# A change to a kernel

A Trainium2 kernel in Tile for eight cores. Each change is traced through the code before it is run; then its result is given, and at the end why.

## The inputs

From the reference program:

~~~python
kernel_name = 'mk_prb_d1_jaxref_r8_554655'
~~~

The reference program's inputs, by name, type and shape, before any split over the cores:

~~~text
L0_attn_hidden_states: bfloat16 [4, 512, 256]
L0_attn_Wi: bfloat16 [256, 256]
L0_attn_Wf: bfloat16 [256, 256]
L0_attn_Wg: bfloat16 [256, 256]
L0_attn_Wo: bfloat16 [256, 256]
L0_attn_gnorm_w: bfloat16 [256]
L0_ffn_w_router: bfloat16 [256, 128]
L0_ffn_w_gate: bfloat16 [256, 1024]
L0_ffn_w_up: bfloat16 [256, 1024]
L0_ffn_w_down: bfloat16 [128, 256]
L0_ffn_amplitudes: bfloat16 [128, 8, 2]
L0_ffn_expert_scale: bfloat16 [128]
L0_ffn_shared_w_gate: bfloat16 [256, 256]
L0_ffn_shared_w_up: bfloat16 [256, 256]
L0_ffn_shared_w_down: bfloat16 [256, 256]
~~~

## The kernel

This version passes the check below.

~~~python
from concourse import mybir, bass
from concourse.masks import make_identity
from concourse.replica_groups import logical_to_physical_core_id, get_dma_mask_from_physical, CoreAddress
F32 = mybir.dt.float32
BF = mybir.dt.bfloat16
ACT = mybir.ActivationFunctionType
OP = mybir.AluOpType
ET = mybir.EngineType
MARK = -float(2 ** 100)
def input_shard_spec():
    return {"L0_attn_hidden_states": (("core_a", "core_b"), "hbm", None)}
def route(arm, frm, to):
    base = arm.logical - arm.logical % 8
    src = logical_to_physical_core_id(base + frm, arm.node_id_4)
    dst = logical_to_physical_core_id(base + to, arm.node_id_4)
    a = CoreAddress.from_physical(dst)
    return a.pnc, a.rid, get_dma_mask_from_physical(src, dst)
def kernel(tc, ins, outs):
    nc = tc.nc
    x_d = ins["L0_attn_hidden_states"]
    out = outs[0]
    H, E, K, I = 256, 128, 8, 128
    V, A, P, G = nc.vector, nc.scalar, nc.tensor, nc.gpsimd
    with (
        tc.sbuf_pool(name="sb", bufs=1) as sb,
        tc.psum_pool(name="pm", bufs=1) as pm,
        tc.manual_schedule(engines={ET.PE, ET.DVE, ET.Activation, ET.Pool, ET.SP}),
    ):
        def T(name, shape, dt=BF):
            return sb.tile(shape, dt, name=name)
        def PS(bank, shape, dt=F32):
            return pm.tile(shape, dt, name="mm", offset=bank * 2048)
        carry = T("carry", [128, 2])
        every = [T(f"every{j}", [128, 8, H]) for j in range(2)]
        x = T("x", [128, 2, H])
        wr = T("wr", [128, 2, E])
        wf = T("wf", [128, 2, H])
        wi = T("wi", [128, 2, H])
        wg = T("wg", [128, 2, H])
        wo = T("wo", [128, 2, H])
        gn = T("gn", [128, 2])
        amp = T("amp", [128, K, 2])
        esc = T("esc", [128, 1])
        wgate = T("wgate", [128, 2, K * I])
        wup = T("wup", [128, 2, K * I])
        wdn = T("wdn", [128, H])
        sg = T("sg", [128, 2, 2 * I])
        su = T("su", [128, 2, 2 * I])
        sd = T("sd", [128, 2, H])
        def kp(ap):
            return ap.rearrange("(c p) n -> p c n", p=128)
        for j in range(2):
            nc.sync.dma_start(out=x[:, j, :], in_=x_d[0, j * 128:(j + 1) * 128, :])
        nc.sync.dma_start(out=wr[:], in_=kp(ins["L0_ffn_w_router"][:, :]))
        nc.sync.dma_start(out=wf[:], in_=kp(ins["L0_attn_Wf"][:, :]))
        nc.sync.dma_start(out=wi[:], in_=kp(ins["L0_attn_Wi"][:, :]))
        nc.sync.dma_start(out=wg[:], in_=kp(ins["L0_attn_Wg"][:, :]))
        nc.sync.dma_start(out=wo[:], in_=kp(ins["L0_attn_Wo"][:, :]))
        for n in range(2):
            s = slice(n * 512, (n + 1) * 512)
            nc.sync.dma_start(out=wgate[:, :, s], in_=kp(ins["L0_ffn_w_gate"][:, s]))
            nc.sync.dma_start(out=wup[:, :, s], in_=kp(ins["L0_ffn_w_up"][:, s]))
            if n == 0:
                nc.sync.dma_start(out=esc[:], in_=ins["L0_ffn_expert_scale"][:].rearrange("(p o) -> p o", o=1))
        nc.sync.dma_start(out=sg[:], in_=kp(ins["L0_ffn_shared_w_gate"][:, :]))
        nc.sync.dma_start(out=su[:], in_=kp(ins["L0_ffn_shared_w_up"][:, :]))
        nc.sync.dma_start(out=sd[:], in_=kp(ins["L0_ffn_shared_w_down"][:, :]))
        nc.sync.dma_start(out=wdn[:], in_=ins["L0_ffn_w_down"][:, :])
        ident = T("ident", [128, 128])
        ones = T("ones", [128, 128])
        mhalf = T("mhalf", [128, 2], F32)
        warm = T("warm", [128, 1], F32)
        zc = T("zc", [128, 2, E + 4], F32)
        o = T("o", [128, 2, 256])
        V.memset(ones[:], 1.0)
        V.memset(warm[:], 0.0)
        V.memset(mhalf[:], -0.5)
        V.memset(zc[:, :, E:], 3.0e38)
        V.memset(o[:, :, 255:256], 0.0)
        make_identity(nc, ident[:])
        A.activation(out=warm[:], in_=warm[:], func=ACT.Exp)
        wps = PS(0, [128, 128])
        def dummy(n):
            for _ in range(n):
                P.matmul(wps[:], lhsT=ones[:], rhs=ones[:], start=True, stop=True)
        dummy(18)
        with tc.collective(
            replica_groups=[list(range(8))],
            shared_outs=[carry[:], every[0][:, 1:8, :], every[1][:, 1:8, :]],
            sems=7,
        ) as cc:
            G.dma_start(out=gn[:], in_=ins["L0_attn_gnorm_w"][:].rearrange("(c p) -> p c", p=128))
            G.dma_start(out=amp[:], in_=ins["L0_ffn_amplitudes"][:, :, :])
            pid = V.partition_id()
            par = pid % 2
            st = T("st", [128, 2, 6], F32)
            mv = T("mv", [128, 2, 2], F32)
            vare = T("vare", [128, 2], F32)
            rstd = T("rstd", [128, 2], F32)
            negm = T("negm", [128, 2], F32)
            xn = T("xn", [128, 2, H])
            xT = T("xT", [128, 2, 256])
            xnT = T("xnT", [128, 2, 256])
            sbc = T("sbc", [128, E], F32)
            rep = T("rep", [128, 2, E + 4], F32)
            top = T("top", [128, 2, 8], F32)
            nb = T("nb", [128, 2], F32)
            zs = T("zs", [128, 2], F32)
            ws = T("ws", [128, 2], F32)
            ex = T("ex", [128, 2, E], F32)
            wsel = T("wsel", [128, 2, E])
            den = T("den", [128, 2], F32)
            rden = T("rden", [128, 2], F32)
            V.bn_stats(out=st[:, 0, :], in_=x[:, 0, :])
            V.bn_aggr(out=mv[:, 0, :], in_=st[:, 0, :])
            V.bn_stats(out=st[:, 1, :], in_=x[:, 1, :])
            V.tensor_scalar(out=vare[:, 0:1], in0=mv[:, 0, 1:2], scalar1=1e-5, scalar2=None, op0=OP.add)
            V.bn_aggr(out=mv[:, 1, :], in_=st[:, 1, :])
            V.tensor_scalar(out=negm[:, 0:1], in0=mv[:, 0, 0:1], scalar1=-1.0, scalar2=None, op0=OP.mult)
            V.tensor_scalar(out=vare[:, 1:2], in0=mv[:, 1, 1:2], scalar1=1e-5, scalar2=None, op0=OP.add)
            V.tensor_scalar(out=negm[:, 1:2], in0=mv[:, 1, 0:1], scalar1=-1.0, scalar2=None, op0=OP.mult)
            for j in range(2):
                G.tensor_tensor(out=rstd[:, j:j + 1], in0=vare[:, j:j + 1], in1=mhalf[:, 0:1], op=OP.pow)
            gnf = T("gnf", [128, 2], F32)
            G.tensor_scalar(out=gnf[:], in0=gn[:], scalar1=-0.25, scalar2=1.0, op0=OP.mult, op1=OP.mult)
            def wtrans(w, nm, bank):
                wT = T(nm, [128, 2, H])
                p = PS(bank, [128, 2, H], BF)
                for c in range(2):
                    for r in range(2):
                        P.transpose(p[:, c, r * 128:(r + 1) * 128], w[:, r, c * 128:(c + 1) * 128], ident[:])
                return wT, p
            def xn_tile(j, bank):
                p = PS(bank, [128, 2, 128], BF)
                V.tensor_scalar(out=xn[:, j, :], in0=x[:, j, :], scalar1=negm[:, j:j + 1], scalar2=rstd[:, j:j + 1], op0=OP.add, op1=OP.mult)
                for c in range(2):
                    P.transpose(p[:, c, :], xn[:, j, c * 128:(c + 1) * 128], ident[:])
                return p
            xtp = [PS(1 + k, [128, 2, 128], BF) for k in range(2)]
            for j in range(2):
                for c in range(2):
                    P.transpose(xtp[j][:, c, :], x[:, j, c * 128:(c + 1) * 128], ident[:])
                A.copy(out=xT[:, :, j * 128:(j + 1) * 128], in_=xtp[j][:])
            dummy(2)
            sp = PS(3, [128, E])
            for c in range(2):
                P.matmul(sp[:], lhsT=ones[:], rhs=wr[:, c, :], start=c == 0, stop=c == 1)
            A.copy(out=sbc[:], in_=sp[:])
            zp = PS(4, [128, 2, E])
            for j in range(2):
                for c in range(2):
                    P.matmul(zp[:, j, :], lhsT=xT[:, c, j * 128:(j + 1) * 128], rhs=wr[:, c, :], start=c == 0, stop=c == 1)
            wfT, wfp = wtrans(wf, "wfT", 5)
            A.copy(out=wfT[:], in_=wfp[:])
            xnp0 = xn_tile(0, 6)
            V.scalar_tensor_tensor(out=zc[:, 0, 0:E], in0=sbc[:], scalar=negm[:, 0:1], in1=zp[:, 0, :], op0=OP.mult, op1=OP.add)
            wiT, wip = wtrans(wi, "wiT", 7)
            A.copy(out=wiT[:], in_=wip[:])
            xnp1 = xn_tile(1, 1)
            V.tensor_copy(out=xnT[:, :, 0:128], in_=xnp0[:])
            V.scalar_tensor_tensor(out=zc[:, 1, 0:E], in0=sbc[:], scalar=negm[:, 1:2], in1=zp[:, 1, :], op0=OP.mult, op1=OP.add)
            V.tensor_copy(out=xnT[:, :, 128:256], in_=xnp1[:])
            wgT, wgp = wtrans(wg, "wgT", 2)
            A.copy(out=wgT[:], in_=wgp[:])
            woT, wop = wtrans(wo, "woT", 3)
            for j in range(2):
                V.max(out=top[:, j, :], in_=zc[:, j, :])
            V.match_replace(out=rep[:, 0, :], in_to_replace=top[:, 0, :], in_values=zc[:, 0, :], imm_value=MARK)
            V.scalar_tensor_tensor(out=nb[:], in0=top[:, :, 4], scalar=-1.0, in1=rstd[:], op0=OP.mult, op1=OP.mult)
            V.match_replace(out=rep[:, 1, :], in_to_replace=top[:, 1, :], in_values=zc[:, 1, :], imm_value=MARK)
            for c in range(2):
                V.tensor_scalar(out=woT[:, c, :], in0=wop[:, c, :], scalar1=gnf[:, c:c + 1], scalar2=None, op0=OP.mult)
            tt = [T(f"tt{m}", [128, 2, 256], F32) for m in range(2)]
            gt = T("gt", [128, 2, 256], F32)
            si = T("si", [128, 2, 256], F32)
            nv = T("nv", [128, 2, 256], F32)
            o2 = T("o2", [128, 2, 256])
            ut = T("ut", [128, 2, 256])
            sgg = T("sgg", [128, 2, 256])
            def proj_half(p, q, wT, m):
                for c in range(2):
                    P.matmul(p[:, q, :], lhsT=wT[:, c, m * 128:(m + 1) * 128], rhs=xnT[:, c, :], start=c == 0, stop=c == 1)
            fi = [PS(4 + k, [128, 2, 256]) for k in range(2)]
            for m in range(2):
                proj_half(fi[m], 0, wfT, m)
                proj_half(fi[m], 1, wiT, m)
            sq = T("sq", [128, K, 2], F32)
            pp = T("pp", [128, K], F32)
            ps4 = T("ps4", [128, 4], F32)
            ps2 = T("ps2", [128, 2], F32)
            ps1 = T("ps1", [128, 1], F32)
            pr = T("pr", [128, 1], F32)
            mixf = T("mixf", [128, K], F32)
            mix = T("mix", [128, K])
            G.tensor_tensor(out=sq[:], in0=amp[:], in1=amp[:], op=OP.mult)
            G.tensor_tensor(out=pp[:], in0=sq[:, :, 0], in1=sq[:, :, 1], op=OP.add)
            G.tensor_tensor(out=ps4[:], in0=pp[:, 0:4], in1=pp[:, 4:8], op=OP.add)
            G.tensor_tensor(out=ps2[:], in0=ps4[:, 0:2], in1=ps4[:, 2:4], op=OP.add)
            G.tensor_tensor(out=ps1[:], in0=ps2[:, 0:1], in1=ps2[:, 1:2], op=OP.add)
            G.tensor_scalar(out=ps1[:], in0=ps1[:], scalar1=1e-8, scalar2=1.0, op0=OP.add, op1=OP.mult)
            def gates(m):
                A.activation(out=tt[m][:], in_=fi[m][:], func=ACT.Tanh, scale=0.5)
                G.tensor_scalar(out=gt[:, m, :], in0=tt[m][:, 0, :], scalar1=0.5, scalar2=0.5, op0=OP.mult, op1=OP.add)
                V.scalar_tensor_tensor(out=si[:, m, :], in0=tt[m][:, 1, :], scalar=1.0, in1=fi[m][:, 1, :], op0=OP.add, op1=OP.mult)
                V.scalar_tensor_tensor(out=nv[:, m, :], in0=tt[m][:, 0, :], scalar=1.0, in1=si[:, m, :], op0=OP.subtract, op1=OP.mult)
            gates(0)
            gates(1)
            V.reciprocal(out=pr[:], in_=ps1[:])
            G.tensor_tensor(out=mixf[:], in0=pp[:], in1=esc[:].to_broadcast([128, K]), op=OP.mult)
            G.tensor_scalar(out=mix[:], in0=mixf[:], scalar1=pr[:, 0:1], scalar2=1.0, op0=OP.mult, op1=OP.mult)
            for j in range(2):
                A.activation(out=ex[:, j, :], in_=zc[:, j, 0:E], func=ACT.Exp, scale=rstd[:, j:j + 1], bias=nb[:, j:j + 1], accum_out=zs[:, j:j + 1])
            for j in range(2):
                V.scalar_tensor_tensor(out=wsel[:, j, :], in0=rep[:, j, 0:E], scalar=MARK, in1=ex[:, j, :], op0=OP.is_equal, op1=OP.mult, accum_out=ws[:, j:j + 1])
            A.activation(out=warm[:], in_=warm[:], func=ACT.Silu)
            with tc.If(par == 0):
                for m in range(2):
                    V.tensor_tensor_scan(out=o[:, m, :], data0=gt[:, m, :], data1=nv[:, m, :], initial=0.0, op0=OP.mult, op1=OP.add)
            V.scalar_tensor_tensor(out=den[:], in0=zs[:], scalar=1e-8, in1=ws[:], op0=OP.mult, op1=OP.add)
            V.reciprocal(out=rden[:], in_=den[:])
            for arm in tc.SwitchCoreId([ET.Pool], n=128):
                r = arm.logical % 8
                if r % 2 == 0:
                    pnc, rid, mask = route(arm, r, r + 1)
                    for m in range(2):
                        cc.remote_dma(carry[:, m:m + 1], o[:, m, 255:256], remote_sem=cc.sems[m], pid=pnc, routing_id=rid, dma_engine_mask=mask)
                else:
                    for m in range(2):
                        cc.wait_inc(cc.sems[m], bin(route(arm, r - 1, r)[2]).count("1"), acquire=[carry[:, m:m + 1]])
            def gate_up(j, n, bg, bu):
                tj = slice(j * 128, (j + 1) * 128)
                s = slice(n * 512, (n + 1) * 512)
                g, u = PS(bg, [128, 512]), PS(bu, [128, 512])
                for c in range(2):
                    P.matmul(g[:], lhsT=xnT[:, c, tj], rhs=wgate[:, c, s], start=c == 0, stop=c == 1)
                for c in range(2):
                    P.matmul(u[:], lhsT=xnT[:, c, tj], rhs=wup[:, c, s], start=c == 0, stop=c == 1)
                return g, u
            def mm_gu(p, w, j, n):
                for c in range(2):
                    P.matmul(p[:], lhsT=xnT[:, c, j * 128:(j + 1) * 128], rhs=w[:, c, n * 512:(n + 1) * 512], start=c == 0, stop=c == 1)
            def act(nm, g):
                sgt = T("sgt" + nm, [128, 512])
                A.activation(out=sgt[:], in_=g[:], func=ACT.Silu)
                return sgt
            def mul(nm, sgt, u):
                bas = T("bas" + nm, [128, 4, 128])
                V.tensor_tensor(out=bas[:].rearrange("p a b -> p (a b)"), in0=sgt[:], in1=u[:], op=OP.mult)
                return bas
            def mul_c(nm, sgt, u, j):
                bas = T("bas" + nm, [128, 4, 128])
                for k in range(4):
                    V.scalar_tensor_tensor(out=bas[:, k, :], in0=u[:, k * 128:(k + 1) * 128], scalar=cj[:, j, 4 + k:5 + k],
                                           in1=sgt[:, k * 128:(k + 1) * 128], op0=OP.mult, op1=OP.mult)
                return bas
            tjs = [slice(j * 128, (j + 1) * 128) for j in range(2)]
            rs = T("rs", [128, 2], F32)
            rse = T("rse", [128, 2], F32)
            mT = T("mT", [128, 2, 128])
            shg = T("shg", [128, 2, 256])
            hT = T("hT", [128, 2, 256])
            apx = T("apx", [128, 2, H], F32)
            ub1 = T("ub1", [128, 512])
            wselT = T("wselT", [128, 2, 128])
            cj = T("cj", [128, 2, K], F32)
            diag = {}
            def mk_diag(j, n):
                diag[j, n] = T(f"diag{j}{n}", [128, 4, 128])
                G.affine_select(out=diag[j, n][:], in_=cj[:, j, n * 4:n * 4 + 4].unsqueeze(2).to_broadcast([128, 4, 128]),
                                compare_op=OP.is_equal, fill=0.0, base=0, pattern=[[0, 4], [-1, 128]], channel_multiplier=1)
            g00, u00 = gate_up(0, 0, 0, 1)
            g01, u01 = gate_up(0, 1, 6, 7)
            gp = PS(2, [128, 2, 256])
            for m in range(2):
                proj_half(gp, m, wgT, m)
            g10, u10 = PS(4, [128, 512]), PS(5, [128, 512])
            mm_gu(g10, wgate, 1, 0)
            wtp = PS(3, [128, 2, 128], BF)
            for j in range(2):
                P.transpose(wtp[:, j, :], wsel[:, j, :], ident[:])
            A.copy(out=wselT[:], in_=wtp[:])
            mm_gu(u10, wup, 1, 0)
            cp = PS(3, [128, 2, K])
            for j in range(2):
                P.matmul(cp[:, j, :], lhsT=wselT[:, j, :], rhs=mix[:], start=True, stop=True)
            V.tensor_tensor(out=cj[:], in0=cp[:], in1=rden[:].unsqueeze(2).to_broadcast([128, 2, K]), op=OP.mult)
            for j, n in ((0, 0), (0, 1), (1, 0)):
                mk_diag(j, n)
            sgt00 = act("00", g00)
            sgt01 = act("01", g01)
            bas00 = mul("00", sgt00, u00)
            A.activation(out=sgg[:], in_=gp[:], func=ACT.Silu)
            sgt10 = act("10", g10)
            g11, u11 = PS(0, [128, 512]), PS(6, [128, 512])
            mm_gu(g11, wgate, 1, 1)
            hg, hu = PS(3, [128, 2, 256]), PS(2, [128, 2, 256])
            for m in range(2):
                proj_half(hg, m, sg, m)
            A.activation(out=shg[:], in_=hg[:], func=ACT.Silu)
            with tc.If(par == 1):
                init = T("init", [128, 2], F32)
                V.tensor_copy(out=init[:], in_=carry[:])
                for m in range(2):
                    V.tensor_tensor_scan(out=o[:, m, :], data0=gt[:, m, :], data1=nv[:, m, :], initial=init[:, m:m + 1], op0=OP.mult, op1=OP.add)
            for c in range(2):
                A.activation(out=o2[:, c, :], in_=o[:, c, :], func=ACT.Square)
            for j in range(2):
                G.tensor_tensor(out=ut[:, :, tjs[j]], in0=o[:, :, tjs[j]], in1=sgg[:, :, tjs[j]], op=OP.mult)
            mm_gu(u11, wup, 1, 1)
            for m in range(2):
                proj_half(hu, m, su, m)
            sgt11 = act("11", g11)
            A.copy(out=ub1[:], in_=u11[:])
            bas01 = mul("01", sgt01, u01)
            mps = [PS(1, [128, 128]), PS(6, [128, 128])]
            fs = [PS(4, [128, H]), PS(0, [128, H])]
            rp = PS(3, [128, 2])
            aps = PS(7, [128, 2, H])
            def combo(j, n, b):
                for k in range(4):
                    P.matmul(mps[j][:], lhsT=b[:, k, :], rhs=diag[j, n][:, k, :], start=(n == 0 and k == 0), stop=(n == 1 and k == 3))
            def p_ap(j):
                for c in range(2):
                    P.matmul(aps[:, j, :], lhsT=ut[:, c, tjs[j]], rhs=woT[:, c, :], start=c == 0, stop=c == 1)
            def p_sd(j, last):
                for c in range(2):
                    P.matmul(fs[j][:], lhsT=hT[:, c, tjs[j]], rhs=sd[:, c, :], start=False, stop=last and c == 1)
            def h_mul(j):
                V.tensor_tensor(out=hT[:, :, tjs[j]], in0=shg[:, :, tjs[j]], in1=hu[:, :, tjs[j]], op=OP.mult)
            P.matmul(fs[0][:], lhsT=ident[:], rhs=x[:, 0, :], start=True, stop=False)
            combo(0, 0, bas00)
            for j in range(2):
                for c in range(2):
                    P.matmul(rp[:, j:j + 1], lhsT=o2[:, c, tjs[j]], rhs=ones[:, 0:1], start=c == 0, stop=c == 1)
            V.tensor_scalar(out=rse[:], in0=rp[:], scalar1=0.0625 / H, scalar2=1e-5, op0=OP.mult, op1=OP.add)
            G.tensor_tensor(out=rs[:], in0=rse[:], in1=mhalf[:], op=OP.pow)
            mk_diag(1, 1)
            combo(0, 1, bas01)
            A.copy(out=mT[:, 0, :], in_=mps[0][:])
            h_mul(0)
            p_ap(0)
            p_ap(1)
            p_sd(0, False)
            P.matmul(fs[1][:], lhsT=ident[:], rhs=x[:, 1, :], start=True, stop=False)
            P.matmul(fs[0][:], lhsT=mT[:, 0, :], rhs=wdn[:], start=False, stop=True)
            for j in range(2):
                A.activation(out=apx[:, j, :], in_=aps[:, j, :], func=ACT.Copy, scale=rs[:, j:j + 1])
            bas10 = mul("10", sgt10, u10)
            bas11 = mul("11", sgt11, ub1)
            h_mul(1)
            combo(1, 0, bas10)
            combo(1, 1, bas11)
            A.copy(out=mT[:, 1, :], in_=mps[1][:])
            p_sd(1, False)
            P.matmul(fs[1][:], lhsT=mT[:, 1, :], rhs=wdn[:], start=False, stop=True)
            fins = [every[j][:, 0, :] for j in range(2)]
            for j in range(2):
                V.tensor_tensor(out=fins[j], in0=apx[:, j, :], in1=fs[j][:], op=OP.add)
            def tot(arm, ranks):
                return sum(bin(route(arm, q, 0)[2]).count("1") for q in ranks)
            pieces = ((0, (0, 1)), (0, (2, 3, 4, 5)), (0, (6, 7)), (1, (0, 1, 2, 3)), (1, (4, 5, 6, 7)))
            for arm in tc.SwitchCoreId([ET.Pool], n=128):
                r = arm.logical % 8
                if r:
                    for j in range(2):
                        g = [p[0] == j and r in p[1] for p in pieces].index(True)
                        pnc, rid, mask = route(arm, r, 0)
                        cc.remote_dma(every[j][:, r, :], fins[j], remote_sem=cc.sems[2 + g], pid=pnc, routing_id=rid, dma_engine_mask=mask)
                else:
                    for g, (j, q) in enumerate(pieces):
                        lo = max(q[0], 1)
                        cc.wait_inc(cc.sems[2 + g], tot(arm, [p for p in q if p]), acquire=[every[j][:, lo:q[-1] + 1, :]])
        o_v = out[:, :, :].flatten().rearrange("(r j p h) -> j p r h", j=2, p=128, h=H)
        spid = nc.sync.partition_id()
        with tc.If(spid == 0):
            for j, q in pieces:
                s = slice(q[0], q[-1] + 1)
                nc.sync.dma_start(out=o_v[j, :, s, :], in_=every[j][:, s, :])
~~~

## The check

Each version is built for the chip and then run in the instruction-level simulator with its race detector on. The run must end, and the outputs must be finite and agree with the reference within bounds. A version can fail by a data race, a semaphore race, a deadlock, NaN or inf, wrong values, a read of memory that it has not written, or a refusal by the build. The simulator fills memory that was never written with NaN and refuses most reads of bytes that still belong to an earlier tile. Tile gives a tile its slot at its first write; tiles of one tag take their slots in the order in which the code first writes them, while other ready work may be reordered; a deadlock over slots is found when the kernel is built.

## Change 1, to the kernel above

~~~diff
--- before.py
+++ after.py
@@ -269,10 +269,10 @@
                 G.affine_select(out=diag[j, n][:], in_=cj[:, j, n * 4:n * 4 + 4].unsqueeze(2).to_broadcast([128, 4, 128]),
                                 compare_op=OP.is_equal, fill=0.0, base=0, pattern=[[0, 4], [-1, 128]], channel_multiplier=1)
             g00, u00 = gate_up(0, 0, 0, 1)
-            g01, u01 = gate_up(0, 1, 6, 7)
             gp = PS(2, [128, 2, 256])
             for m in range(2):
                 proj_half(gp, m, wgT, m)
+            g01, u01 = gate_up(0, 1, 6, 7)
             g10, u10 = PS(4, [128, 512]), PS(5, [128, 512])
             mm_gu(g10, wgate, 1, 0)
             wtp = PS(3, [128, 2, 128], BF)
@@ -284,7 +284,7 @@
             for j in range(2):
                 P.matmul(cp[:, j, :], lhsT=wselT[:, j, :], rhs=mix[:], start=True, stop=True)
             V.tensor_tensor(out=cj[:], in0=cp[:], in1=rden[:].unsqueeze(2).to_broadcast([128, 2, K]), op=OP.mult)
-            for j, n in ((0, 0), (0, 1), (1, 0)):
+            for j, n in ((0, 0), (0, 1), (1, 0), (1, 1)):
                 mk_diag(j, n)
             sgt00 = act("00", g00)
             sgt01 = act("01", g01)
@@ -304,8 +304,7 @@
                     V.tensor_tensor_scan(out=o[:, m, :], data0=gt[:, m, :], data1=nv[:, m, :], initial=init[:, m:m + 1], op0=OP.mult, op1=OP.add)
             for c in range(2):
                 A.activation(out=o2[:, c, :], in_=o[:, c, :], func=ACT.Square)
-            for j in range(2):
-                G.tensor_tensor(out=ut[:, :, tjs[j]], in0=o[:, :, tjs[j]], in1=sgg[:, :, tjs[j]], op=OP.mult)
+            V.tensor_tensor(out=ut[:, :, tjs[0]], in0=o[:, :, tjs[0]], in1=sgg[:, :, tjs[0]], op=OP.mult)
             mm_gu(u11, wup, 1, 1)
             for m in range(2):
                 proj_half(hu, m, su, m)
@@ -334,28 +333,28 @@
                     P.matmul(rp[:, j:j + 1], lhsT=o2[:, c, tjs[j]], rhs=ones[:, 0:1], start=c == 0, stop=c == 1)
             V.tensor_scalar(out=rse[:], in0=rp[:], scalar1=0.0625 / H, scalar2=1e-5, op0=OP.mult, op1=OP.add)
             G.tensor_tensor(out=rs[:], in0=rse[:], in1=mhalf[:], op=OP.pow)
-            mk_diag(1, 1)
+            G.tensor_tensor(out=ut[:, :, tjs[1]], in0=o[:, :, tjs[1]], in1=sgg[:, :, tjs[1]], op=OP.mult)
             combo(0, 1, bas01)
             A.copy(out=mT[:, 0, :], in_=mps[0][:])
             h_mul(0)
             p_ap(0)
-            p_ap(1)
             p_sd(0, False)
+            P.matmul(fs[0][:], lhsT=mT[:, 0, :], rhs=wdn[:], start=False, stop=True)
             P.matmul(fs[1][:], lhsT=ident[:], rhs=x[:, 1, :], start=True, stop=False)
-            P.matmul(fs[0][:], lhsT=mT[:, 0, :], rhs=wdn[:], start=False, stop=True)
-            for j in range(2):
-                A.activation(out=apx[:, j, :], in_=aps[:, j, :], func=ACT.Copy, scale=rs[:, j:j + 1])
+            A.activation(out=apx[:, 0, :], in_=aps[:, 0, :], func=ACT.Copy, scale=rs[:, 0:1])
             bas10 = mul("10", sgt10, u10)
             bas11 = mul("11", sgt11, ub1)
+            fins = [every[j][:, 0, :] for j in range(2)]
+            V.tensor_tensor(out=fins[0], in0=apx[:, 0, :], in1=fs[0][:], op=OP.add)
             h_mul(1)
             combo(1, 0, bas10)
+            p_ap(1)
+            A.activation(out=apx[:, 1, :], in_=aps[:, 1, :], func=ACT.Copy, scale=rs[:, 1:2])
             combo(1, 1, bas11)
             A.copy(out=mT[:, 1, :], in_=mps[1][:])
             p_sd(1, False)
             P.matmul(fs[1][:], lhsT=mT[:, 1, :], rhs=wdn[:], start=False, stop=True)
-            fins = [every[j][:, 0, :] for j in range(2)]
-            for j in range(2):
-                V.tensor_tensor(out=fins[j], in0=apx[:, j, :], in1=fs[j][:], op=OP.add)
+            V.tensor_tensor(out=fins[1], in0=apx[:, 1, :], in1=fs[1][:], op=OP.add)
             def tot(arm, ranks):
                 return sum(bin(route(arm, q, 0)[2]).count("1") for q in ranks)
             pieces = ((0, (0, 1)), (0, (2, 3, 4, 5)), (0, (6, 7)), (1, (0, 1, 2, 3)), (1, (4, 5, 6, 7)))
~~~

### Trace

1. The hunks in order.
 - a: the matmuls of `gp` (bank 2) are issued before those of `g01, u01` (banks 6, 7).
 - b: `mk_diag(1, 1)` joins the first loop on Pool (`diag11`, `cj`).
 - c: the Pool loop for `ut` is replaced by a VectorE product for `tjs[0]`, right after the ScalarE squares.
 - d: the `tjs[1]` half of `ut` stays on Pool, issued after `rs`, where `mk_diag(1, 1)` stood.
 - e: `p_ap(1)` (bank 7) moves behind `combo(1, 0)`. The `wdn` matmul closing `fs[0]` (bank 4) now precedes the `ident` matmul opening `fs[1]` (bank 0).
 - f: `apx` is split, half 0 before `bas10` and half 1 after `p_ap(1)`.
 - g: `fins` is defined earlier, `fins[0]` is added before `h_mul(1)`, and `fins[1]` stays last.
 No semaphore, pool tag or remote DMA is edited.

2. Hunk a: can `gp` take bank 2 that early? Bank 2 held `xtp[1]`, then `wgp`. The last reader of `wgp` is `A.copy(out=wgT[:], in_=wgp[:])`, which stands in the ScalarE queue before the Tanh of `gates`. That copy needs only the `wg` transposes, which are earlier on TensorE. `proj_half(gp, m, wgT, m)` needs `wgT` and `xnT`, both already produced. Banks 6 and 7 held `xnp0` and `wip`. Their readers, the `xnT` copy on VectorE and `A.copy(out=wiT...)`, are also early and need nothing from `gp`. `gp` runs two groups per half in sequence (m=0 c=0,1, then m=1 c=0,1). The second `start` clears bits of a finished group only, and the Trainium skill's PSUM page says that bits, not data, are cleared. No cycle arises here.

3. Hunk b: `cj` is written in full, [128, 2, 8], by the VectorE product before the loop. `diag[1, 1]` reads `cj[:, 1, 4:8]`, which is inside it. The tile name `diag11` is unique and was allocated before, so space is unchanged. `combo(1, 1, bas11)` finds the key in `diag`. Pool does the extra select before `ut` and `rs`, and its only input is `cj`, so it can stall nothing in a loop.

4. Hunk c: are the operands of the VectorE product written?
 - `o` comes from the scans: on even cores in the `par == 0` block, on odd cores in the `par == 1` block. Both blocks precede the product on VectorE.
 - `sgg` is written by `A.activation(out=sgg[:], in_=gp[:], func=ACT.Silu)`, earlier in the text. ScalarE reaches it after `sgt00` and `sgt01`, which need only `g00` and `g01`.
 - All three operands are bf16 in SBUF starting at partition 0, a legal `tensor_tensor` with no quadrant mismatch.

 Queue order on VectorE does not by itself make the scan's result visible. The scan and the product are traced accesses of the tile `o`, and Tile tracks read-after-write and places the wait. Those accesses overlap, columns 0 to 127 of each m, so the dependency is seen.

5. Hunk d: the second half of `ut` reads columns 128 to 255 of `o` and `sgg` and writes columns 128 to 255 of `ut`. The two engines write disjoint columns, which together cover what `p_ap` reads: `ut[:, c, tjs[j]]`. `p_ap(0)` reads only the VectorE half and `p_ap(1)` only the Pool half. On Pool the product waits behind `rs`, which waits for `rse`, which waits for `rp`. The `rp` matmuls need `o2` and bank 3 free of `hg`, which `shg` read. They precede `p_ap(0)` on TensorE, and none needs `ut`.

6. Hunk e, accumulation.
 - `fs[0]`: `ident` start, then `p_sd(0, False)` two matmuls, then `wdn` with stop. All are in bank 4, unbroken by another start there.
 - `fs[1]`: `ident` start in bank 0, then `p_sd(1)` two, then `wdn` stop. Bank 0 held `g11`, read by `sgt11`.
 - `mps[1]` in bank 6: `combo(1, 0)` opens at k=0, `p_ap(1)` works in bank 7 between, and `combo(1, 1)` stops at k=3. The interposed start is in another bank, so the bits of bank 6 survive.
 - `aps` fills bank 7 exactly: 2·256·4 = 2048 bytes. `p_ap(1)` starts with half 0 complete. Its clear leaves the data of half 0 alone.

7. Does `A.activation(out=apx[:, 0, :]...)` now collide with `p_ap(1)`? ScalarE reads columns 0 to 255 of bank 7 while TensorE may write columns 256 to 511 of the same bank. By the Trainium skill's PSUM page this would be a collision even with disjoint bytes. Both are accesses of the one tensor `aps`, and Tile serialises any two engines on a same bank within a tensor. TensorE therefore waits for that activation. A wait cycle would need the activation to depend on later TensorE work. It needs `p_ap(0)`, earlier on TensorE, and `rs`, which depends only on `rp`. ScalarE's preceding `mT[:, 0, :]` copy needs `combo(0, 1)`, also earlier. No cycle.

8. Hunk g: VectorE now holds `h_mul(1)` behind `fins[0]`. `fins[0]` needs `apx` half 0 (step 7) and `fs[0]` closed. Closing needs `hT` half 0 from `h_mul(0)`, ahead on VectorE, and `mT` half 0. TensorE reaches that `wdn` matmul before anything that needs `bas10`, `bas11` or `h_mul(1)`. After it, `combo(1, 0)` needs `bas10`, already ahead of `fins[0]`; `p_ap(1)` needs the Pool half; `p_sd(1)` needs `h_mul(1)`, which follows `fins[0]`. ScalarE's `apx` half 1 waits for `p_ap(1)`, then `mT` half 1 waits for `combo(1, 1)`, and neither feeds `p_ap(1)`. The order is acyclic.

9. `fins[0]` has one PSUM input and one fp32 SBUF input, as before, and writes `every[0][:, 0, :]`, outside the shared slots 1 to 7. The final Pool switch reads `fins` after both writes in the text, and its counts on `cc.sems[2 + g]` are untouched.

10. Weighing: no operand is unwritten, no start cuts an open group, and the four queues have a consistent order. The riskiest new access is `p_ap(1)` writing bank 7 after the early read of `aps[:, 0, :]`; it closes because both use the single tile `aps = PS(7, [128, 2, H])`, so the same-bank wait applies. A smaller risk is the VectorE read of `o` straight after a conditional block. The forecast is a pass.

Verdict before the run: it passes the check (chance of passing: 88 in 100).

### Result

The version passed the check.

## Why change 1 passed

A near version read memory that it had not written, or went out of bounds:

~~~text
concourse.bass_interp.WorkerFailure: Worker process crashed during simulation: 3 (exit code 1), 4 (exit code 1)
Worker 3 raised RuntimeError: Attempt to read data for psum tensor mm_679 (id: 32) accessed memory that's potentially conflicting with
- mm_606 (line 32, id: 18)
(The other workers' errors are in this exception's `raised`, and on stderr.)
~~~

From that version to this one:

~~~diff
--- before.py
+++ after.py
@@ -342,6 +342,5 @@
             P.matmul(fs[0][:], lhsT=mT[:, 0, :], rhs=wdn[:], start=False, stop=True)
             P.matmul(fs[1][:], lhsT=ident[:], rhs=x[:, 1, :], start=True, stop=False)
-            for j in range(2):
-                A.activation(out=apx[:, j, :], in_=aps[:, j, :], func=ACT.Copy, scale=rs[:, j:j + 1])
+            A.activation(out=apx[:, 0, :], in_=aps[:, 0, :], func=ACT.Copy, scale=rs[:, 0:1])
             bas10 = mul("10", sgt10, u10)
             bas11 = mul("11", sgt11, ub1)
@@ -351,4 +350,5 @@
             combo(1, 0, bas10)
             p_ap(1)
+            A.activation(out=apx[:, 1, :], in_=aps[:, 1, :], func=ACT.Copy, scale=rs[:, 1:2])
             combo(1, 1, bas11)
             A.copy(out=mT[:, 1, :], in_=mps[1][:])
~~~

The easiest break is the ScalarE read of the second half of `aps`. The change moves `p_ap(1)`, the only writer of `aps[:, 1, :]`, behind `combo(1, 0)`. The reader must move with it, and it does: `A.activation(out=apx[:, 1, :], in_=aps[:, 1, :], func=ACT.Copy, scale=rs[:, 1:2])` stands directly after `p_ap(1)`, so Tile has a write to make it wait for.

The near version kept the loop `for j in range(2)` above `bas10`. Its j=1 trip read `aps[:, 1, :]` when only `p_ap(0)` had been issued. The two differing hunks are exactly that loop and the later line.

The message fits: a read of one `mm` PSUM tensor touched memory "potentially conflicting with" an earlier one. Counted in the order of the `PS` calls, from `wps` as the first, `u01` is the 18th tile and `aps` the 32nd, which are the ids 18 and 32 of the message. So `mm_679` is `aps` and `mm_606` is `u01`, the previous tile in bank 7, whose columns 256 to 511 no write through `aps` had yet claimed.

The deciding rule comes from the stated check: the simulator refuses most reads of bytes that still belong to an earlier tile. In the kernel before the change both `p_ap` calls preceded the loop.

The remaining new overlap, `p_ap(1)` writing bank 7 after the read of half 0, is serialised by Tile because both use the one tensor `aps`.

The trace in hindsight. The forecast was right. Step 8 holds the deciding fact, "`apx` half 1 waits for `p_ap(1)`", but only inside a check for cycles. Step 10 named the bank 7 collision as the riskiest access, and its "no operand is unwritten" covers the real hazard without quoting the reader and writer together. Step 6 counted bank 7 as 2048 bytes correctly but did not name its earlier tile, `u01`, whose reader `bas01` comes earlier on VectorE. One phrase is false: step 2 says that `gp` runs two groups per half, but each half is one group of two matmuls, c=0 and c=1, so there are two groups in all. Its conclusion, that the second `start` clears bits of a finished group only, still holds. The pass settles, for the simulator, the doubt in step 10 about reading `o` after the conditional block, the accumulation order in step 6 and the queue order in steps 7 and 8. It does not settle the chip, which was not run.

To carry over. When a matmul that fills part of a PSUM tile is moved later, check that every reader of that part moves behind it; otherwise it reads bytes that may still belong to the bank's previous tile.
